# A change to a kernel

A Trainium2 kernel in Tile for eight cores. Each change is traced through the code before it is run; then its result is given, and at the end why.

## The reference

~~~python
import numpy as np
import jax
import jax.numpy as jnp
def _softmax(x, axis=-1):
    return jax.nn.softmax(x, axis=axis)
def _gelu(x):
    return jax.nn.gelu(x, approximate=True)
def _silu(x):
    return jax.nn.silu(x)
def _sigmoid(x):
    return jax.nn.sigmoid(x)
def _layernorm(x, axis=-1, eps=1e-05):
    m = jnp.mean(x, axis=axis, keepdims=True)
    v = jnp.var(x, axis=axis, keepdims=True)
    return (x - m) / jnp.sqrt(v + eps)
def _scatter_add(tgt, idx, src, axis=0):
    return tgt.at[idx].add(src)
def _segment_sum(src, seg, n):
    return jax.ops.segment_sum(src, seg, n)
kernel_name = 'mk_seq_postln_d1_jaxref_r8_7f11da'
def setup_float32(seed: int=0):
    np.random.seed(seed)
    _w = jnp.asarray
    def _L0_attn_setup():
        import jax, jax.numpy as jnp
        import numpy as np
        B, S, E, H = (2, 256, 256, 16)
        D = E // H
        NEG = -1e+30
        def alibi_slopes(n_heads):
            return jnp.asarray(2.0 ** (-8.0 * np.arange(1, n_heads + 1) / n_heads), dtype=jnp.float32)
        key = jax.random.key(0)
        ks = jax.random.split(key, 5)
        sc = 0.02
        return {'x': jax.random.normal(ks[0], (B, S, E), dtype=jnp.float32), 'Wq': jax.random.normal(ks[1], (E, E), dtype=jnp.float32) * sc, 'Wk': jax.random.normal(ks[2], (E, E), dtype=jnp.float32) * sc, 'Wv': jax.random.normal(ks[3], (E, E), dtype=jnp.float32) * sc, 'Wo': jax.random.normal(ks[4], (E, E), dtype=jnp.float32) * sc, 'bo': jnp.zeros((E,), dtype=jnp.float32)}
    _L0_attn_in = _L0_attn_setup()
    def _L0_ffn_setup():
        import jax, jax.numpy as jnp
        import numpy as np
        H = 256
        E = 64
        I = 64
        SI = 64
        TOP_K = 8
        B, T = (2, 64)
        key = jax.random.key(0)
        ks = jax.random.split(key, 8)
        s = 0.02
        return {'h': jax.random.normal(ks[0], (B, T, H), jnp.float32), 'gate_w': jax.random.normal(ks[1], (E, H), jnp.float32) * s, 'gu_w': jax.random.normal(ks[2], (E, 2 * I, H), jnp.float32) * s, 'dp_w': jax.random.normal(ks[3], (E, H, I), jnp.float32) * s, 'sh_gate_w': jax.random.normal(ks[4], (SI, H), jnp.float32) * s, 'sh_up_w': jax.random.normal(ks[5], (SI, H), jnp.float32) * s, 'sh_down_w': jax.random.normal(ks[6], (H, SI), jnp.float32) * s, 'sh_gate1_w': jax.random.normal(ks[7], (1, H), jnp.float32) * s}
    _L0_ffn_in = _L0_ffn_setup()
    _d = {'L0_attn_x': _L0_attn_in['x'], 'L0_attn_Wq': _L0_attn_in['Wq'], 'L0_attn_Wk': _L0_attn_in['Wk'], 'L0_attn_Wv': _L0_attn_in['Wv'], 'L0_attn_Wo': _L0_attn_in['Wo'], 'L0_attn_bo': _L0_attn_in['bo'], 'L0_ffn_gate_w': _L0_ffn_in['gate_w'], 'L0_ffn_gu_w': _L0_ffn_in['gu_w'], 'L0_ffn_dp_w': _L0_ffn_in['dp_w'], 'L0_ffn_sh_gate_w': _L0_ffn_in['sh_gate_w'], 'L0_ffn_sh_up_w': _L0_ffn_in['sh_up_w'], 'L0_ffn_sh_down_w': _L0_ffn_in['sh_down_w'], 'L0_ffn_sh_gate1_w': _L0_ffn_in['sh_gate1_w']}
    _x0 = _d['L0_attn_x']
    _d['L0_attn_x'] = jax.random.normal(jax.random.fold_in(jax.random.key(0), 1), (4, 512, 256), dtype=_x0.dtype)
    del _x0
    return _d
def reference_float32(L0_attn_x, L0_attn_Wq, L0_attn_Wk, L0_attn_Wv, L0_attn_Wo, L0_attn_bo, L0_ffn_gate_w, L0_ffn_gu_w, L0_ffn_dp_w, L0_ffn_sh_gate_w, L0_ffn_sh_up_w, L0_ffn_sh_down_w, L0_ffn_sh_gate1_w):
    def _L0_attn_ref(x, Wq, Wk, Wv, Wo, bo):
        import jax, jax.numpy as jnp
        import numpy as np
        B, S, E, H = (2, 256, 256, 16)
        D = E // H
        NEG = -1e+30
        def alibi_slopes(n_heads):
            return jnp.asarray(2.0 ** (-8.0 * np.arange(1, n_heads + 1) / n_heads), dtype=jnp.float32)
        b, s, e = x.shape
        q = (x @ Wq).reshape(b, s, H, D).transpose(0, 2, 1, 3)
        k = (x @ Wk).reshape(b, s, H, D).transpose(0, 2, 1, 3)
        v = (x @ Wv).reshape(b, s, H, D).transpose(0, 2, 1, 3)
        scores = jnp.einsum('bhqd,bhkd->bhqk', q, k)
        i = jnp.arange(s)[:, None]
        j = jnp.arange(s)[None, :]
        causal = j <= i
        scores = jnp.where(causal[None, None], scores, NEG)
        bias = alibi_slopes(H)[:, None, None] * (j - i).astype(jnp.float32)
        scores = scores + bias[None]
        scores = scores / jnp.sqrt(jnp.float32(D))
        w = jax.nn.softmax(scores, axis=-1)
        ctx = jnp.einsum('bhqk,bhkd->bqhd', w, v).reshape(b, s, e)
        return ctx @ Wo + bo
    def _L0_ffn_ref(h, gate_w, gu_w, dp_w, sh_gate_w, sh_up_w, sh_down_w, sh_gate1_w):
        import jax, jax.numpy as jnp
        import numpy as np
        H = 256
        E = 64
        I = 64
        SI = 64
        TOP_K = 8
        B, T = (2, 64)
        Bb, Tt, Hh = h.shape
        x = h.reshape(Bb * Tt, Hh)
        N = x.shape[0]
        logits = x @ gate_w.T
        topv, topi = jax.lax.top_k(logits, TOP_K)
        rw = jax.nn.softmax(topv.astype(jnp.float32), axis=-1).astype(x.dtype)
        W = jnp.zeros((N, E), x.dtype).at[jnp.arange(N)[:, None], topi].set(rw)
        gu = jnp.einsum('nh,eih->nei', x, gu_w)
        gate, up = (gu[..., :I], gu[..., I:])
        inter = jax.nn.silu(gate) * up
        inter_w = inter * W[:, :, None]
        out = jnp.einsum('nei,ehi->nh', inter_w, dp_w)
        sh_inter = jax.nn.silu(x @ sh_gate_w.T) * (x @ sh_up_w.T)
        sh_out = sh_inter @ sh_down_w.T
        sh_g = jax.nn.sigmoid(x @ sh_gate1_w.T)
        out = out + sh_g * sh_out
        return out.reshape(Bb, Tt, Hh)
    x = L0_attn_x
    x = _layernorm(x + _L0_attn_ref(x, L0_attn_Wq, L0_attn_Wk, L0_attn_Wv, L0_attn_Wo, L0_attn_bo), axis=-1)
    x = _layernorm(x + _L0_ffn_ref(x, L0_ffn_gate_w, L0_ffn_gu_w, L0_ffn_dp_w, L0_ffn_sh_gate_w, L0_ffn_sh_up_w, L0_ffn_sh_down_w, L0_ffn_sh_gate1_w), axis=-1)
    return x
def setup_inputs():
    return {k: jnp.asarray(v).astype(jnp.bfloat16) for k, v in setup_float32(0).items()}
def reference(**inputs):
    out = reference_float32(**{k: v.astype(jnp.float32) for k, v in inputs.items()})
    return jax.tree.map(lambda v: v.astype(jnp.bfloat16), out)
~~~

## The kernel

This version passes the check below.

~~~python
import random
from contextlib import ExitStack
import numpy as np
import ml_dtypes
import concourse.bass as bass
from concourse import mybir
BF = mybir.dt.bfloat16
F32 = mybir.dt.float32
AF = mybir.ActivationFunctionType
OP = mybir.AluOpType
GROUPS = [list(range(8))]
def input_shard_spec():
    batch = ("core_a", "core_b")
    every = ("core_a", "core_b", "hbm")
    return {
        "L0_attn_x": (batch, None, None),
        "L0_ffn_gu_w": (every, None, None),
        "L0_ffn_dp_w": (every, None, None),
    }
def _split3(a):
    out = []
    rest = np.asarray(a, np.float32)
    for _ in range(3):
        p = rest.astype(ml_dtypes.bfloat16)
        out.append(p)
        rest = rest - p.astype(np.float32)
    return out
def _constants():
    bf = ml_dtypes.bfloat16
    slopes = (2.0 ** (-8.0 * np.arange(1, 17) / 16)).astype(np.float32)
    ident = np.eye(128).astype(bf)
    place = np.zeros((5, 4, 4, 32), bf)
    for g in range(4):
        for r in range(4):
            for n, p in enumerate(_split3(slopes[4 * g + r:4 * g + r + 1])):
                place[0, g, r, 16 + n] = place[1, g, r, 19 + n] = place[4, g, r, 22 + n] = 1
                place[2, g, r, 22 + n] = place[3, g, r, 16 + n] = place[3, g, r, 19 + n] = p[0]
    value = np.zeros((5, 2, 384), bf)
    j = np.arange(512)
    value[0, :, :256] = (j % 128).reshape(2, 256).astype(bf)
    value[1, :, :256] = (j - j % 128).reshape(2, 256).astype(bf)
    value[2, :, :256] = value[3, :, 256:] = 1
    value[4, :, 256:] = (-2.0 * np.arange(256)).reshape(2, 128).astype(bf)
    aug = np.concatenate([place.reshape(5, 512), value.reshape(5, 768)], axis=1)
    jl, ql = np.arange(128)[:, None], np.arange(64)[None, :]
    mask = np.stack([(jl <= 2 * ql + p) for p in range(2)], axis=1).astype(bf)
    q, j = np.arange(128)[:, None], np.arange(512)[None, :]
    hide = np.stack([np.where(j <= 256 + 2 * q + p, 0.0, -1e30) for p in range(2)], axis=1).astype(np.float32)
    return ident, np.ascontiguousarray(aug), np.ascontiguousarray(mask), np.ascontiguousarray(hide)
class Buf:
    def __init__(self, ring):
        self.ring, self.users, self.t = ring, [], None
class Task:
    def __init__(self, opts, emit, deps, alloc, uses, rank, ready, lat):
        self.opts, self.emit, self.deps, self.allocs, self.rank, self.ready, self.lat = opts, emit, deps, alloc, rank, ready, lat
        self.succ, self.done, self.on = [], None, None
        for d in deps:
            d.succ.append(self)
        for b in alloc:
            b.users.append(self)
        for b in uses:
            b.users.append(self)
class Planner:
    CROSS = 0.16
    def __init__(self, rings, free):
        self.tasks, self.rings, self.free = [], rings, free
        self.filler, self.warm_until = None, 0.0
    def add(self, opts, emit, deps=(), alloc=(), uses=(), rank=0.0, ready=0.0, lat=0.0):
        t = Task(opts, emit, [d for d in deps if d is not None], list(alloc), list(uses), rank, ready, lat)
        self.tasks.append(t)
        return t
    def plan(self, seed, spread):
        rng = random.Random(seed)
        rank = {}
        for n, t in enumerate(reversed(self.tasks)):
            rank[t] = max([t.rank + spread * rng.uniform(-1, 1)] + [rank[u] for u in t.succ]) + min(t.opts.values())
        waits = {t: len(t.deps) for t in self.tasks}
        owners = {r: [] for r in self.rings}
        free = dict(self.free)
        done, on, order = {}, {}, []
        pool = {e: [] for e in free}
        def open_(t):
            for e in t.opts:
                r = t.ready
                for d in t.deps:
                    if not (e == "PE" and on[d] == "PE"):
                        r = max(r, done[d] + d.lat + (0.08 if on[d] == e else self.CROSS))
                    else:
                        r = max(r, done[d])
                pool[e].append((t, r))
        for t in self.tasks:
            if not waits[t]:
                open_(t)
        while len(order) < len(self.tasks):
            best = None
            for e in free:
                cand, t0 = [], None
                for t, r in pool[e]:
                    taken = {}
                    for b in t.allocs:
                        n, own = self.rings[b.ring], owners[b.ring]
                        k = taken[b.ring] = taken.get(b.ring, 0) + 1
                        if len(own) + k > n:
                            old = own[len(own) + k - 1 - n]
                            if any(u not in done for u in old.users):
                                r = None
                                break
                            r = max([r] + [done[u] + self.CROSS for u in old.users])
                    if r is None:
                        continue
                    st = max(r, free[e])
                    if len(t.opts) > 1 and any(max(r, free[o]) + d + 0.001 < st + t.opts[e] for o, d in t.opts.items() if o != e):
                        continue
                    cand.append((st, t))
                    if t0 is None or st < t0:
                        t0 = st
                if t0 is None or (best and t0 >= best[0]):
                    continue
                st, t = max((c for c in cand if c[0] <= t0 + 0.04), key=lambda c: rank[c[1]])
                best = (t0, st, e, t)
            _, st, e, t = best
            on[t], done[t] = e, st + t.opts[e]
            free[e] = done[t]
            for b in t.allocs:
                owners[b.ring].append(b)
            for o in t.opts:
                pool[o] = [c for c in pool[o] if c[0] is not t]
            order.append((t, e, st))
            for u in t.succ:
                waits[u] -= 1
                if not waits[u]:
                    open_(u)
        return max(done.values()), order
    def run(self, seeds, spread):
        _, order = min((self.plan(n, spread if n else 0.0) for n in seeds), key=lambda p: p[0])
        busy = None
        for t, e, st in order:
            if e == "PE":
                if busy is not None and st < self.warm_until:
                    self.filler(int((st - busy - 0.05) / 0.07))
                busy = st + t.opts[e]
            t.emit(e)
def kernel(tc, ins, outs):
    nc = tc.nc
    out = outs[0]
    ident_d, aug_d, mask_d, hide_d = (nc.inline_tensor(a, name=n) for a, n in zip(_constants(), ("c_id", "c_aug", "c_mask", "c_hide")))
    x = ins["L0_attn_x"]
    wd = [nc.dram_tensor(f"w_route{b}", [65, 128], BF) for b in range(2)]
    with tc.sbuf_pool(name="keep", bufs=1) as kp, tc.sbuf_pool(name="work", bufs=3) as wp:
        ident = kp.tile([128, 128], BF, name="ident")
        xf = kp.tile([128, 4, 256], BF, name="xf")
        xo = kp.tile([128, 2, 256], BF, name="xo")
        aug = kp.tile([128, 1280], BF, name="aug")
        zw = kp.tile([128, 128], BF, name="zw")
        nc.vector.memset(zw[:], 0.0)
        nc.vector.memset(aug[:], 0.0)
        mask = kp.tile([128, 64], BF, name="mask")
        wq = kp.tile([128, 2, 256], BF, name="wq")
        wk = kp.tile([128, 2, 256], BF, name="wk")
        wv = kp.tile([128, 2, 256], BF, name="wv")
        wo = kp.tile([128, 2, 256], BF, name="wo")
        bo = kp.tile([1, 256], BF, name="bo")
        gun = kp.tile([128, 4, 2, 256], BF, name="gun")
        dpn = kp.tile([128, 2, 8, 64], BF, name="dpn")
        gwn = kp.tile([65, 256], BF, name="gwn")
        shn = kp.tile([128, 256], BF, name="shn")
        sdn = kp.tile([128, 2, 64], BF, name="sdn")
        def wload(eng, t, n):
            eng.dma_start(out=t[:], in_=ins["L0_attn_" + n].rearrange("(k p) e -> p k e", p=128))
        gu = ins["L0_ffn_gu_w"].rearrange("(k two) (g i) h -> two i k g h", two=2, g=2)
        dpv = ins["L0_ffn_dp_w"].rearrange("e (t p) i -> p t e i", p=128)
        xv = x[0].rearrange("(b p two) e -> p b two e", two=2, p=128)
        xb = x[0].rearrange("(h b p) e -> h p b e", h=2, p=128)
        nc.sync.dma_start(out=xf[:, 0:2], in_=xb[0])
        nc.scalar.dma_start(out=ident[:], in_=ident_d[:, :])
        wload(nc.sync, wk, "Wk")
        wload(nc.scalar, wq, "Wq")
        nc.scalar.dma_start(out=aug[0:5, :], in_=aug_d[:, :])
        nc.sync.dma_start(out=xf[:, 2:4], in_=xb[1])
        for g in range(2):
            for e2 in range(2):
                nc.sync.dma_start(out=gun[64 * e2:64 * e2 + 64, :, g, :], in_=gu[e2][:, :, g, :])
        wload(nc.sync, wv, "Wv")
        for t in range(2):
            nc.sync.dma_start(out=dpn[:, t], in_=dpv[:, t])
        par = nc.gpsimd.partition_id() % 2
        nc.gpsimd.dma_start(out=mask[:], in_=mask_d[:, bass.ds(par, 1), :].rearrange("p o e -> p (o e)"))
        nc.gpsimd.dma_start(out=xo[:], in_=xv[:, :, bass.ds(par, 1), :].rearrange("p b o e -> p b (o e)"))
        wload(nc.gpsimd, wo, "Wo")
        nc.gpsimd.dma_start(out=sdn[:], in_=ins["L0_ffn_sh_down_w"].rearrange("(t p) i -> p t i", p=128))
        nc.gpsimd.dma_start(out=gwn[0:64, :], in_=ins["L0_ffn_gate_w"][:, :])
        nc.gpsimd.dma_start(out=gwn[64:65, :], in_=ins["L0_ffn_sh_gate1_w"][:, :])
        nc.gpsimd.dma_start(out=bo[:], in_=ins["L0_attn_bo"][:].unsqueeze(0))
        nc.gpsimd.dma_start(out=shn[0:64, :], in_=ins["L0_ffn_sh_gate_w"][:, :])
        nc.gpsimd.dma_start(out=shn[64:128, :], in_=ins["L0_ffn_sh_up_w"][:, :])
        wqs = kp.tile([128, 2, 16, 32], BF, name="wqs")
        wks = kp.tile([128, 2, 16, 32], BF, name="wks")
        vaug = kp.tile([128, 4, 16, 17], BF, name="vaug")
        ones1 = kp.tile([1, 128], BF, name="ones1")
        mhalf = kp.tile([128, 1], F32, name="mhalf")
        pa = [kp.tile([128, 512], BF, name=f"pa{i}") for i in range(8)]
        pb = [kp.tile([128, 2, 256], BF, name=f"pb{i}") for i in range(8)]
        xT = kp.tile([128, 2, 512], BF, name="xT")
        xoT = kp.tile([128, 2, 256], BF, name="xoT")
        kqs = [kp.tile([128, 2, 384], BF, name=f"kqs{g}") for g in range(4)]
        mine = [kp.tile([128, 512], BF, name=f"mine{k}") for k in range(4)]
        mdp = [kp.tile([128, 512], BF, name=f"mdp{k}") for k in range(2)]
        every = [kp.tile([128, 8, 512], BF, name=f"every{k}") for k in range(4)]
        edp = [kp.tile([128, 8, 512], BF, name=f"edp{k}") for k in range(2)]
        x1 = [kp.tile([128, 256], F32, name=f"x1_{b}") for b in range(2)]
        x1T = [kp.tile([128, 2, 128], BF, name=f"x1T{b}") for b in range(2)]
        gwT = kp.tile([128, 2, 65], BF, name="gwT")
        shT = kp.tile([128, 2, 128], BF, name="shT")
        sdT = kp.tile([128, 256], BF, name="sdT")
        wb = [kp.tile([128, 32, 128], BF, name=f"wb{b}") for b in range(2)]
        wsh = [kp.tile([128, 128], BF, name=f"wsh{b}") for b in range(2)]
        h2s = [kp.tile([128, 128], BF, name=f"h2s{b}") for b in range(2)]
        ybuf = [kp.tile([128, 256], BF, name=f"ybuf{b}") for b in range(2)]
        yall = [kp.tile([128, 8, 256], BF, name=f"yall{b}") for b in range(2)]
        good = [kp.tile([128, 16], BF, name=f"good{b}") for b in range(2)]
        mood = kp.tile([128, 2], F32, name="mood")
        moods = kp.tile([128, 16], F32, name="moods")
        total = kp.tile([1, 1], mybir.dt.int32, name="total")
        sumf = kp.tile([1, 1], F32, name="sumf")
        onec = kp.tile([128, 1], F32, name="onec")
        hide = kp.tile([128, 512], F32, name="hide")
        with (
            tc.psum_pool(name="ps", bufs=1) as pp,
            ExitStack() as stack,
        ):
            cc = stack.enter_context(tc.collective(replica_groups=GROUPS, shared_outs=[e[:] for e in every + edp + yall + [moods]], sems=9))
            ysem = 6
            eng = {"DVE": nc.vector, "ACT": nc.scalar, "POOL": nc.gpsimd}
            RB = {"S": 6, "PA": 8, "PB": 8}
            pl = Planner(RB, {"PE": 11.5, "ACT": 12.4, "DVE": 11.7, "POOL": 17.1, "DMA": 17.8, "SP": 17.0})
            add = pl.add
            def cp(e, o, i):
                if e == "ACT":
                    nc.scalar.copy(o, i)
                else:
                    eng[e].tensor_copy(o, i)
            def misc(shape, dt=F32):
                return pp.tile(shape, dt, name="s", bufs=6)
            def bank(shape):
                return pp.tile(shape, F32, name="s", bufs=6)
            def av_tile(b):
                return pp.tile([128, 512], F32, name=f"av{b}", bufs=1)
            av0, av1 = av_tile(0), av_tile(1)
            av = [t[:, 0:272].rearrange("p (h d) -> p h d", d=17) for t in (av0, av1)]
            started = [False, False]
            def warm(t, n, start):
                for _ in range(n):
                    nc.tensor.matmul(t, zw[:], zw[:], start=start, stop=True, skip_group_check=True)
            pl.filler, pl.warm_until = lambda n: warm(av1[:, 384:512], n, False), 36.0
            def through(pe, pe_emit, shape, dt, opts, evac, deps=(), edeps=(), ready=0.0, eready=0.0, rank=0.0):
                buf = Buf("S")
                def first(e):
                    buf.t = misc(shape, dt)
                    pe_emit(buf.t)
                t1 = add({"PE": pe}, first, deps, alloc=[buf], ready=ready, rank=rank)
                return add(opts, lambda e: evac(e, buf.t), [t1, *edeps], uses=[buf], ready=eready, rank=rank)
            def strip_copy(dst, src, opts, rdy):
                def emit(e):
                    cp(e, dst[:, :, :, 0:16], src[:].rearrange("p k (h d) -> p k h d", d=16))
                return add(opts, emit, ready=rdy)
            wks_t = strip_copy(wks, wk, {"DVE": 0.202}, 11.8)
            wqs_t = strip_copy(wqs, wq, {"ACT": 0.48}, 12.2)
            def x_transpose(hf):
                def pe(t):
                    for kt in range(2):
                        for b in range(2):
                            nc.tensor.transpose(t[:, kt, 128 * b:128 * b + 128], xf[:, 2 * hf + b, 128 * kt:128 * kt + 128], ident[:])
                return through(0.43 - 0.15 * hf, pe, [128, 2, 256], BF, {"ACT": 0.478} if hf else {"DVE": 0.331}, lambda e, t: cp(e, xT[:, :, 256 * hf:256 * hf + 256], t[:]), ready=11.5 + 1.8 * hf, rank=160 if hf else 165)
            xt = [x_transpose(hf) for hf in range(2)]
            def own_columns(hf):
                def emit(e):
                    nc.vector.tensor_copy(xoT[:, :, 128 * hf:128 * hf + 128], xT[:, :, 256 * hf:256 * hf + 256][:, :, bass.ds(dpar, 128, 2)])
                return add({"DVE": 0.202}, emit, [xt[hf]], rank=160 if hf else 165)
            xot = [own_columns(hf) for hf in range(2)]
            st_t = {}
            def strips(g, hf, rank):
                def pe(t):
                    nc.tensor.matmul(t[:], aug[:, 128 * g:128 * g + 128], aug[:, 512 + 384 * hf:896 + 384 * hf], start=True, stop=False, skip_group_check=True)
                    for kt in range(2):
                        nc.tensor.matmul(t[:, 0:256], wks[:, kt, 4 * g:4 * g + 4, :].rearrange("p h d -> p (h d)"), xT[:, kt, 256 * hf:256 * hf + 256], start=False, stop=True, skip_group_check=True)
                    for kt in range(2):
                        nc.tensor.matmul(t[:, 256:384], wqs[:, kt, 4 * g:4 * g + 4, :].rearrange("p h d -> p (h d)"), xoT[:, kt, 128 * hf:128 * hf + 128], start=False, stop=True, skip_group_check=True)
                st_t[g, hf] = through(0.6 if g + hf else 0.8, pe, [128, 384], F32, {"DVE": 0.47, "ACT": 0.37}, lambda e, t: cp(e, kqs[g][:, hf, :], t[:]), [xt[hf], xot[hf], wks_t, wqs_t], rank=rank, ready=12.4)
            for hf in range(2):
                for g in range(4):
                    strips(g, hf, 157 - 4 * g if hf else (164, 163, 158.6, 158.5)[g])
            def v_proj(b):
                def pe(t):
                    for kt in range(2):
                        nc.tensor.matmul(t[:], xT[:, kt, 128 * b:128 * b + 128], wv[:, kt, :], start=kt == 0, stop=kt == 1)
                return through(0.27, pe, [128, 256], F32, {"DVE": 0.331, "ACT": 0.27}, lambda e, t: cp(e, vaug[:, b, :, 0:16], t[:].rearrange("p (h d) -> p h d", d=16)), [xt[b // 2]], ready=15.95)
            vp_t = [v_proj(b) for b in range(4)]
            def share(n, pe, dst, all_, sem, ready, rank):
                t = through(0.28, pe, [128, 512], BF, {"DVE": 0.331, "ACT": 0.478}, lambda e, t: cp(e, dst[:], t[:]), ready=ready, rank=rank)
                def send(e):
                    inc = cc.remote_dma_broadcast_einops(all_[:], dst[:], remote_sem=cc.sems[sem], repeat="R p f -> S p R f")
                    cc.wait_inc(cc.sems[sem], inc, acquire=[all_[:]])
                s = add({"POOL": 0.06}, send, [t], rank=rank)
                return add({"DMA": 2.92}, lambda e: None, [s], lat=0.8, rank=rank)
            def gu_pe(k):
                def pe(t):
                    for g in range(2):
                        for kt in range(2):
                            c = (2 * g + kt) * 128
                            nc.tensor.transpose(t[:, c:c + 128], gun[:, k, g, 128 * kt:128 * kt + 128], ident[:])
                return pe
            def dp_pe(m):
                def pe(t):
                    for i in range(2):
                        for kt in range(2):
                            c = (2 * i + kt) * 128
                            nc.tensor.transpose(t[:, c:c + 128], dpn[:, kt, 4 * m + 2 * i:4 * m + 2 * i + 2, :].rearrange("p e i -> p (e i)"), ident[:])
                return pe
            ag = [share("gu", gu_pe(k), mine[k], every[k], k, (15.6, 18.6, 21.5, 24.4)[k], 163 - k) for k in range(4)]
            agd = [share("dp", dp_pe(m), mdp[m], edp[m], 4 + m, 27.3 + 2.9 * m, 159 - m) for m in range(2)]
            exps, av_t, ctr = [], [[], []], [0, 0]
            def score(s, col, g, r, kb, q0, q1):
                k, q = kqs[g][32 * r:32 * r + 32, kb // 2, :], kqs[g][32 * r:32 * r + 32, q0 // 128, :]
                c = 256 + q0 % 128
                nc.tensor.matmul(s[:, col:col + q1 - q0], k[:, 128 * (kb % 2):128 * (kb % 2) + 128], q[:, c:c + q1 - q0], start=True, stop=True)
            def av_mm(b, h, lhsT, kb):
                nc.tensor.matmul(av[b][:, h, :], lhsT, vaug[:, kb, h, :], start=not started[b], stop=True, skip_group_check=True)
                started[b] = True
            QR = ((0, 1), (2, 3))
            HR = ((0, 1, 2, 3),)
            def interleaved(parts):
                for step in zip(*parts):
                    for a in step:
                        score(*a)
            def heads(g, rs, rank):
                sb, pb_ = [Buf("S") for _ in rs], [Buf("PA") for _ in rs]
                def scores(e):
                    parts = []
                    for i, r in enumerate(rs):
                        sb[i].t = bank([128, 512])
                        pb_[i].t = pa[ctr[0] % 8]
                        ctr[0] += 1
                        parts.append([(sb[i].t, 64, g, r, 3, 192, 256)] + [(sb[i].t, 128 + 128 * n, g, r, kb, 128, 256) for n, kb in enumerate((2, 1, 0))])
                    interleaved(parts)
                def exp_emit(i):
                    return lambda e: nc.scalar.activation(pb_[i].t[:, 64:], sb[i].t[:, 64:512], AF.Exp, scale=0.25)
                def mask_emit(i):
                    def emit(e):
                        dg = pb_[i].t[:].rearrange("p (c e) -> p c e", e=64)[:, 1:3, :]
                        eng[e].tensor_tensor(dg, dg, mask[:].unsqueeze(1).broadcast_to([128, 2, 64]), op=OP.mult)
                    return emit
                def values(i):
                    def emit(e):
                        for n, kb in enumerate((3, 2, 1, 0)):
                            av_mm(1, 4 * g + rs[i], pb_[i].t[:, 128 * n:128 * n + 128], kb)
                    return emit
                s = add({"PE": 0.34}, scores, [st_t[g, 0], st_t[g, 1]], alloc=sb + pb_, rank=rank)
                for i in range(len(rs)):
                    t = add({"ACT": 0.425}, exp_emit(i), [s], uses=[sb[i], pb_[i]], rank=rank)
                    exps.append(t)
                    t = add({"DVE": 0.135, "POOL": 0.385}, mask_emit(i), [t], uses=[pb_[i]], rank=rank)
                    av_t[1].append(add({"PE": 0.14}, values(i), [t, *vp_t], uses=[pb_[i]], rank=rank))
            def quads(gs, rs, b, rank):
                sb, pb_ = [Buf("S") for _ in rs], [Buf("PB") for _ in rs]
                def scores(e):
                    parts = []
                    for i, r in enumerate(rs):
                        sb[i].t = bank([128, 512])
                        pb_[i].t = pb[ctr[1] % 8]
                        ctr[1] += 1
                        parts.append([])
                        for j in range(2):
                            parts[i].append((sb[i].t, 256 * j + 64, gs[j], r, 2 * b + 1, 128 * b + 64, 128 * b + 128))
                            parts[i].append((sb[i].t, 256 * j + 128, gs[j], r, 2 * b, 128 * b, 128 * b + 128))
                    interleaved(parts)
                def exp_emit(i):
                    return lambda e: nc.scalar.activation(pb_[i].t[:, :, 64:], sb[i].t[:].rearrange("p (j c) -> p j c", j=2)[:, :, 64:256], AF.Exp, scale=0.25)
                def mask_emit(i):
                    def emit(e):
                        dg = pb_[i].t[:].rearrange("p j (c e) -> p j c e", e=64)[:, :, 1:3, :]
                        eng[e].tensor_tensor(dg, dg, mask[:].unsqueeze(1).unsqueeze(1).broadcast_to([128, 2, 2, 64]), op=OP.mult)
                    return emit
                def values(i):
                    def emit(e):
                        for j in range(2):
                            h = 4 * gs[j] + rs[i]
                            av_mm(b, h, pb_[i].t[:, j, 128:256], 2 * b)
                            av_mm(b, h, pb_[i].t[:, j, 0:128], 2 * b + 1)
                    return emit
                s = add({"PE": 0.31}, scores, [st_t[g, b] for g in gs], alloc=sb + pb_, rank=rank)
                for i in range(len(rs)):
                    t = add({"ACT": 0.37}, exp_emit(i), [s], uses=[sb[i], pb_[i]], rank=rank)
                    exps.append(t)
                    t = add({"DVE": 0.202, "POOL": 0.625}, mask_emit(i), [t], uses=[pb_[i]], rank=rank)
                    av_t[b].append(add({"PE": 0.14}, values(i), [t, *vp_t[2 * b:2 * b + 2]], uses=[pb_[i]], rank=rank))
            for n, gs in enumerate(((0, 1), (2, 3))):
                for rs in QR:
                    quads(gs, rs, 0, 160 - 3 * n - 0.1 * rs[0])
            for g in range(4):
                for rs in HR:
                    heads(g, rs, 152.5 - 4 * g - 0.1 * rs[0])
            def transposed(n, pe, shape, part, evac, dur):
                return through(0.14, pe, shape, BF, {"DVE": dur, "ACT": dur + 0.07}, evac, ready=18.6, rank=100)
            def gw_pe(t):
                for kt in range(2):
                    nc.tensor.transpose(t[:, kt, 0:65], gwn[:, 128 * kt:128 * kt + 128], ident[0:65, 0:65])
            def sh_pe(t):
                for kt in range(2):
                    nc.tensor.transpose(t[:, kt, :], shn[:, 128 * kt:128 * kt + 128], ident[:])
            def sd_pe(t):
                for kt in range(2):
                    nc.tensor.transpose(t[:, 128 * kt:128 * kt + 128], sdn[:, kt, :], ident[:])
            gw_t = transposed("gw", gw_pe, [128, 2, 66], 128, lambda e, t: cp(e, gwT[:], t[:, :, 0:65]), 0.132)
            sh_t = transposed("sh", sh_pe, [128, 2, 128], 128, lambda e, t: cp(e, shT[:], t[:]), 0.198)
            sd_t = transposed("sd", sd_pe, [64, 256], 64, lambda e, t: cp(e, sdT[64:128, :], t[:]), 0.198)
            def layernorm(src, deps, rank, outs_, uses=()):
                st = wp.tile([128, 6], F32, name="st", bufs=4)
                mv = wp.tile([128, 2], F32, name="mv", bufs=4)
                ve = wp.tile([128, 1], F32, name="ve", bufs=4)
                rs = wp.tile([128, 1], F32, name="rs", bufs=4)
                t = add({"DVE": 0.331}, lambda e: nc.vector.bn_stats(st[:], src()), deps, uses=uses, rank=rank)
                t = add({"DVE": 0.075}, lambda e: nc.vector.bn_aggr(mv[:], st[:]), [t], rank=rank)
                t = add({"DVE": 0.07}, lambda e: nc.vector.tensor_scalar(ve[:], mv[:, 1:2], 1e-5, None, op0=OP.add), [t], rank=rank)
                t = add({"POOL": 0.505}, lambda e: nc.gpsimd.tensor_tensor(rs[:], ve[:], mhalf[:], op=OP.pow), [t], rank=rank)
                return [
                    add({"DVE": d}, lambda e, o=o: nc.vector.tensor_scalar(o, src(), mv[:, 0:1], rs[:], op0=OP.subtract, op1=OP.mult), [t], uses=uses, rank=rank + k)
                    for o, d, k in outs_
                ]
            x1t, x1t_t = [None, None], [None, None]
            def post_attention(b, rank):
                rz = wp.tile([128, 16], F32, name="rz", bufs=2)
                ctx = wp.tile([128, 256], BF, name="ctx", bufs=2)
                ctxT = wp.tile([128, 256], BF, name="ctxT", bufs=2)
                x1b = wp.tile([128, 256], BF, name="x1b", bufs=2)
                ob = {}
                rz_of[b] = rz
                t = rz_t[b] = add({"DVE": 0.165}, lambda e: nc.vector.reciprocal(rz[:], av[b][:, :, 16]), av_t[b], rank=rank)
                ctx_t = add({"DVE": 0.335}, lambda e: nc.vector.tensor_tensor(ctx[:].rearrange("p (h d) -> p h d", d=16), av[b][:, :, 0:16], rz[:].unsqueeze(2).broadcast_to([128, 16, 16]), op=OP.mult), [t], rank=rank)
                def pe(t):
                    for kt in range(2):
                        nc.tensor.transpose(t[:, 128 * kt:128 * kt + 128], ctx[:, 128 * kt:128 * kt + 128], ident[:])
                c = through(0.14, pe, [128, 256], BF, {"DVE": 0.198, "ACT": 0.27}, lambda e, t: cp(e, ctxT[:], t[:]), [ctx_t], rank=rank)
                def res_emit(e):
                    ob[0] = av_tile(b)[:, 0:256]
                    nc.tensor.matmul(ob[0], ident[:], xo[:, b, :], start=True, stop=False, skip_group_check=True)
                    nc.tensor.matmul(ob[0], ones1[:], bo[:], start=False, stop=False, skip_group_check=True)
                def o_emit(e):
                    for kt in range(2):
                        nc.tensor.matmul(ob[0], ctxT[:, 128 * kt:128 * kt + 128], wo[:, kt, :], start=False, stop=kt == 1, skip_group_check=True)
                o = add({"PE": 0.27}, res_emit, [ctx_t], rank=rank - 1, ready=18.5)
                o = add({"PE": 0.27}, o_emit, [c, o], rank=rank)
                n, x1t[b] = layernorm(lambda: ob[0], [o], rank, [(x1b[:], 0.452, 0), (x1[b][:], 0.452, -8)])
                def pe2(t):
                    for kt in range(2):
                        nc.tensor.transpose(t[:, 128 * kt:128 * kt + 128], x1b[:, 128 * kt:128 * kt + 128], ident[:])
                x1t_t[b] = through(0.14, pe2, [128, 256], BF, {"DVE": 0.198, "ACT": 0.27}, lambda e, t: cp(e, x1T[b][:].rearrange("p k q -> p (k q)"), t[:]), [n], rank=rank)
                return x1t[b]
            wb_t = [[None, None], [None, None]]
            wsh_t = [None, None]
            def router(b, rank):
                def tile(n, shape, dt=F32):
                    return wp.tile(shape, dt, name=n, bufs=2)
                def v(d, fn, deps, k=0.0):
                    return add({"DVE": d}, lambda e: fn(), deps, rank=rank + k)
                def pe(t):
                    for kt in range(2):
                        nc.tensor.matmul(t[:], x1T[b][:, kt, :], gwT[:, kt, :], start=kt == 0, stop=kt == 1)
                lg, m8, nm, th = tile("lg", [128, 65]), tile("m8", [128, 8]), tile("nm", [128, 1]), tile("th", [128, 65])
                lr, mk, den, e1 = tile("lr", [128, 64]), tile("mk", [128, 64]), tile("den", [128, 64]), tile("e1", [128, 64])
                e2, sm, rd, w = tile("e2", [128, 64]), tile("sm", [128, 1]), tile("rd", [128, 1]), tile("w", [128, 65], BF)
                wT = tile("wT", [65, 128], BF)
                t_lg = through(0.09, pe, [128, 65], F32, {"DVE": 0.132}, lambda e, t: nc.vector.tensor_copy(lg[:], t[:]), [x1t_t[b], gw_t], rank=rank)
                t_m = v(0.135, lambda: nc.vector.max(m8[:], lg[:, 0:64]), [t_lg])
                t_n = v(0.07, lambda: nc.vector.tensor_scalar(nm[:], m8[:, 0:1], -0.5, None, op0=OP.mult), [t_m])
                t_th = add({"ACT": 0.24}, lambda e: nc.scalar.activation(th[:, 0:64], lg[:, 0:64], AF.Tanh, bias=nm[:], scale=0.5), [t_n], rank=rank)
                t_sg = add({"ACT": 0.1}, lambda e: nc.scalar.activation(th[:, 64:65], lg[:, 64:65], AF.Tanh, scale=0.5), [t_lg], rank=rank - 2)
                t_lr = v(0.135, lambda: nc.vector.match_replace(lr[:], m8[:], lg[:, 0:64], -3.0e38), [t_m])
                t_mk = v(0.135, lambda: nc.vector.tensor_tensor(mk[:], lr[:], lg[:, 0:64], op=OP.not_equal), [t_lr])
                t_d = v(0.102, lambda: nc.vector.tensor_scalar(den[:], th[:, 0:64], -1.0, 1.0, op0=OP.mult, op1=OP.add), [t_th])
                t_d = v(0.469, lambda: nc.vector.reciprocal(den[:], den[:]), [t_d])
                t_e = v(0.135, lambda: nc.vector.scalar_tensor_tensor(e1[:], th[:, 0:64], 1.0, mk[:], op0=OP.add, op1=OP.mult), [t_th, t_mk])
                t_e = v(0.135, lambda: nc.vector.scalar_tensor_tensor(e2[:], e1[:], 1.0, den[:], op0=OP.mult, op1=OP.mult, accum_out=sm[:]), [t_e, t_d])
                t_r = v(0.075, lambda: nc.vector.reciprocal(rd[:], sm[:]), [t_e])
                t_ws = add({"POOL": 0.151}, lambda e: nc.gpsimd.tensor_scalar(w[:, 64:65], th[:, 64:65], 0.5, 0.5, op0=OP.mult, op1=OP.add), [t_sg], rank=rank)
                t_w = v(0.163, lambda: nc.vector.tensor_scalar(w[:, 0:64].rearrange("p (two k r) -> p r k two", two=2, k=4), e2[:].rearrange("p (r k two) -> p r k two", two=2, k=4), rd[:], None, op0=OP.mult), [t_r])
                t_wT = through(0.07, lambda t: nc.tensor.transpose(t[:], w[:], ident[:]), [65, 128], BF, {"DVE": 0.131, "ACT": 0.17}, lambda e, t: cp(e, wT[:], t[:]), [t_w, t_ws], rank=rank)
                t_wd = add({"SP": 0.06}, lambda e: nc.sync.dma_start(out=wd[b][:, :], in_=wT[:]), [t_wT], rank=rank, lat=2.2)
                def spread(e, c):
                    for e2_ in range(2):
                        src = wd[b][32 * e2_ + 16 * c:32 * e2_ + 16 * c + 16, :].rearrange("n t -> (n t)")
                        nc.sync.dma_start(out=wb[b][64 * e2_:64 * e2_ + 64, 16 * c:16 * c + 16, :].rearrange("p n t -> p (n t)"), in_=src.unsqueeze(0).broadcast_to([64, 2048]))
                last = t_wd
                for c in range(2):
                    last = add({"SP": 0.1}, lambda e, c=c: spread(e, c), [last], rank=rank, lat=1.2)
                    wb_t[b][c] = add({"DMA": 1.5}, lambda e: None, [last], lat=1.0, rank=rank)
                wsh_t[b] = add({"SP": 0.1}, lambda e: nc.sync.dma_start(out=wsh[b][64:128, :], in_=wd[b][64:65, :].broadcast_to([64, 128])), [last], lat=2.0)
            acc, pend, acc_t = [None, None], {}, [[], []]
            def experts(b, u, rank, ctx_t, silu_ok):
                k, r0 = u // 4, 2 * (u % 4)
                gb = Buf("S")
                sg, h1, h2 = {}, {}, {}
                def gu(e):
                    gb.t = bank([128, 2, 2, 128])
                    for j in range(2):
                        for g in range(2):
                            for kt in range(2):
                                c = (2 * g + kt) * 128
                                nc.tensor.matmul(gb.t[:, j, g, :], every[k][:, r0 + j, c:c + 128], x1T[b][:, kt, :], start=kt == 0, stop=kt == 1)
                def silu(e):
                    sg[0] = wp.tile([128, 2, 128], BF, name="sg", bufs=6)
                    nc.scalar.activation(sg[0][:], gb.t[:, :, 0, :], AF.Silu)
                def mul(e):
                    h1[0] = wp.tile([128, 2, 128], BF, name="h1", bufs=32)
                    nc.vector.tensor_tensor(h1[0][:], sg[0][:], gb.t[:, :, 1, :], op=OP.mult)
                def weight(e):
                    h2[0] = wp.tile([128, 2, 128], BF, name="h2", bufs=32)
                    eng[e].tensor_tensor(h2[0][:], h1[0][:], wb[b][:, 8 * k + r0:8 * k + r0 + 2, :], op=OP.mult)
                def down(e):
                    first = acc[b] is None
                    if first:
                        acc[b] = av_tile(b)
                    for j in range(2):
                        nc.tensor.matmul(acc[b][:, 0:256], h2[0][:, j, :], edp[k // 2][:, r0 + j, 256 * (k % 2):256 * (k % 2) + 256], start=first and j == 0, stop=False, skip_group_check=True)
                t = add({"PE": 0.53}, gu, [x1t_t[b], ag[k], *silu_ok], alloc=[gb], rank=rank)
                t = add({"ACT": 0.27}, silu, [t, *silu_ok], uses=[gb], rank=rank)
                t = add({"DVE": 0.335}, mul, [t], uses=[gb], rank=rank)
                t = add({"DVE": 0.202, "POOL": 0.63}, weight, [t, wb_t[b][k // 2]], rank=rank)
                acc_t[b].append(add({"PE": 0.27}, down, [t, ctx_t, agd[k // 2]], rank=rank))
            def shared_expert(b, rank, ctx_t, silu_ok):
                gb = Buf("S")
                sg = wp.tile([128, 128], BF, name="sgs", bufs=2)
                h1 = wp.tile([128, 128], BF, name="h1s", bufs=2)
                def gu(e):
                    gb.t = bank([128, 128])
                    for kt in range(2):
                        nc.tensor.matmul(gb.t[:], shT[:, kt, :], x1T[b][:, kt, :], start=kt == 0, stop=kt == 1)
                def down(e):
                    first = acc[b] is None
                    if first:
                        acc[b] = av_tile(b)
                    nc.tensor.matmul(acc[b][:, 0:256], h2s[b][:], sdT[:], start=first, stop=False, skip_group_check=True)
                t = add({"PE": 0.14}, gu, [x1t_t[b], sh_t, *silu_ok], alloc=[gb], rank=rank)
                t = add({"ACT": 0.16}, lambda e: nc.scalar.activation(sg[64:128, :], gb.t[0:64, :], AF.Silu), [t, *silu_ok], uses=[gb], rank=rank)
                t = add({"DVE": 0.2}, lambda e: nc.vector.tensor_tensor(h1[64:128, :], sg[64:128, :], gb.t[64:128, :], op=OP.mult), [t], uses=[gb], rank=rank)
                t = add({"DVE": 0.135}, lambda e: nc.vector.tensor_tensor(h2s[b][64:128, :], h1[64:128, :], wsh[b][64:128, :], op=OP.mult), [t, wsh_t[b]], rank=rank)
                acc_t[b].append(add({"PE": 0.14}, down, [t, ctx_t, sd_t], rank=rank))
            ov = out.rearrange("n (b p two) e -> b p n (two e)", b=2, two=2)
            def finish_block(b, rank):
                y = wp.tile([128, 256], F32, name="y", bufs=2)
                t = add({"DVE": 0.335}, lambda e: nc.vector.tensor_tensor(y[:], acc[b][:, 0:256], x1[b][:], op=OP.add), acc_t[b] + [x1t[b]], rank=rank)
                (t,) = layernorm(lambda: y[:], [t], rank, [(ybuf[b][:], 0.2, 0)])
                def send(e):
                    inc = cc.remote_dma_broadcast_einops(yall[b][:], ybuf[b][:], remote_sem=cc.sems[ysem + b], repeat="R p f -> S p R f")
                    cc.wait_inc(cc.sems[ysem + b], inc, acquire=[yall[b][:]])
                t = add({"POOL": 0.06}, send, [t], rank=rank)
                add({"SP": 0.06}, lambda e: nc.sync.dma_start(out=ov[b], in_=yall[b][:].rearrange("p (n two) e -> p n (two e)", two=2)), [t], ready=0, rank=rank)
            def judge():
                ts = []
                for b in range(2):
                    def inside(e, b=b):
                        z = rz_of[b]
                        nc.vector.tensor_scalar(good[b][:], z[:], 1e-20, None, op0=OP.is_ge)
                        nc.vector.scalar_tensor_tensor(good[b][:], z[:], 1e20, good[b][:], op0=OP.is_le, op1=OP.mult, accum_out=mood[:, b:b + 1])
                    ts.append(add({"DVE": 0.27}, inside, [rz_t[b]], rank=20))
                def send(e):
                    inc = cc.remote_dma_broadcast_einops(moods[:].rearrange("p (r f) -> p r f", r=8), mood[:], remote_sem=cc.sems[8], repeat="R p f -> S p R f")
                    cc.wait_inc(cc.sems[8], inc, acquire=[moods[:]])
                t = add({"POOL": 0.06}, send, ts, rank=20)
                t = add({"DMA": 0.3}, lambda e: None, [t], lat=3.0, rank=20)
                t = through(0.1, lambda t: nc.tensor.matmul(t[:], onec[:], moods[:], start=True, stop=True), [1, 16], F32, {"DVE": 0.1}, lambda e, t: nc.vector.reduce_sum(sumf[:], t[:], axis=mybir.AxisListType.X), [t], rank=5)
                add({"POOL": 0.1}, lambda e: nc.gpsimd.tensor_copy(total[:], sumf[:]), [t], rank=5)
            rz_of, rz_t = [None, None], [None, None]
            ctx_t = [post_attention(0, 156), post_attention(1, 90)]
            judge()
            router(0, 85)
            router(1, 80)
            for b in range(2):
                for u in range(16):
                    experts(b, u, 40 - 20 * b - u, ctx_t[b], exps)
                shared_expert(b, 40 - 20 * b - 8, ctx_t[b], exps)
                finish_block(b, 45 - 35 * b)
            with tc.manual_schedule(engines={mybir.EngineType.PE, mybir.EngineType.Activation, mybir.EngineType.Pool, mybir.EngineType.DVE}):
                dpar = nc.vector.partition_id() % 2
                nc.vector.memset(wks[:, :, :, 16:32], 0.0)
                nc.vector.memset(wqs[:, :, :, 16:32], 0.0)
                nc.vector.memset(vaug[:, :, :, 16:17], 1.0)
                nc.vector.memset(ones1[:], 1.0)
                nc.vector.memset(onec[:], 1.0)
                nc.vector.memset(mhalf[:], -0.5)
                nc.vector.memset(sdT[0:64, :], 0.0)
                for t in h2s:
                    nc.vector.memset(t[0:64, :], 0.0)
                for t in pa:
                    nc.vector.memset(t[:, 0:64], 0.0)
                for t in pb:
                    nc.vector.memset(t[:, :, 0:64], 0.0)
                warm(av1[:, 384:512], 22, True)
                pl.run(range(1), 4.0)
                within = nc.values_load(total[:], min_val=0, max_val=32768)
            stack.close()
            def at_once(opts, emit, *args, **kw):
                emit(next(iter(opts)))
            def attention_with_max(b):
                av[b], started[b], n = av_tile(b)[:, 0:272].rearrange("p (h d) -> p h d", d=17), False, 256 * b + 256
                for h in range(16):
                    row = kqs[h // 4][32 * (h % 4):32 * (h % 4) + 32]
                    s, pT = misc([128, n]), misc([128, n], BF)
                    sm = wp.tile([128, n], F32, name=f"sm{b}", bufs=2)
                    mx = wp.tile([128, 1], F32, name="mx", bufs=2)
                    p = wp.tile([128, n], BF, name=f"p{b}", bufs=2)
                    pTs = wp.tile([128, n], BF, name=f"pT{b}", bufs=2)
                    for hf in range(b + 1):
                        nc.tensor.matmul(s[:, 256 * hf:256 * hf + 256], row[:, b, 256:384], row[:, hf, 0:256], start=True, stop=True)
                    nc.vector.tensor_tensor(sm[:], s[:], hide[:, 512 - n:512], op=OP.add)
                    nc.vector.reduce_max(mx[:], sm[:], axis=mybir.AxisListType.X)
                    nc.vector.tensor_scalar(mx[:], mx[:], -0.25, None, op0=OP.mult)
                    nc.scalar.activation(p[:], sm[:], AF.Exp, bias=mx[:], scale=0.25)
                    for kb in range(n // 128):
                        nc.tensor.transpose(pT[:, 128 * kb:128 * kb + 128], p[:, 128 * kb:128 * kb + 128], ident[:])
                    nc.vector.tensor_copy(pTs[:], pT[:])
                    for kb in range(n // 128):
                        av_mm(b, h, pTs[:, 128 * kb:128 * kb + 128], kb)
            with tc.If(within < 32768):
                add, ysem = at_once, 0
                acc[:] = [None, None]
                with tc.collective(replica_groups=GROUPS, shared_outs=[e[:] for e in yall], sems=2) as cc:
                    side = nc.gpsimd.partition_id() % 2
                    nc.gpsimd.dma_start(out=hide[:], in_=hide_d[:, bass.ds(side, 1), :].rearrange("p o e -> p (o e)"))
                    for b in range(2):
                        attention_with_max(b)
                        post_attention(b, 0)
                        router(b, 0)
                        for u in range(16):
                            experts(b, u, 0, None, [])
                        shared_expert(b, 0, None, [])
                        finish_block(b, 0)
~~~

## The check

Each version is built for the chip and then run in the instruction-level simulator with its race detector on. The run must end, and the outputs must be finite and agree with the reference within bounds. A version can fail by a data race, a semaphore race, a deadlock, NaN or inf, wrong values, a read of memory that it has not written, or a refusal by the build. The simulator fills memory that was never written with NaN and refuses most reads of bytes that still belong to an earlier tile. Tile gives a tile its slot at its first write; tiles of one tag take their slots in the order in which the code first writes them, while other ready work may be reordered; a deadlock over slots is found when the kernel is built.

## Change 1, to the kernel above

~~~diff
--- before.py
+++ after.py
@@ -222,6 +222,8 @@
         moods = kp.tile([128, 16], F32, name="moods")
         total = kp.tile([1, 1], mybir.dt.int32, name="total")
         sumf = kp.tile([1, 1], F32, name="sumf")
+        ln50 = kp.tile([128, 1], F32, name="ln50")
+        nc.vector.memset(ln50[:], 50.0)
         onec = kp.tile([128, 1], F32, name="onec")
         hide = kp.tile([128, 512], F32, name="hide")
         with (
@@ -343,7 +345,7 @@
                         parts.append([(sb[i].t, 64, g, r, 3, 192, 256)] + [(sb[i].t, 128 + 128 * n, g, r, kb, 128, 256) for n, kb in enumerate((2, 1, 0))])
                     interleaved(parts)
                 def exp_emit(i):
-                    return lambda e: nc.scalar.activation(pb_[i].t[:, 64:], sb[i].t[:, 64:512], AF.Exp, scale=0.25)
+                    return lambda e: nc.scalar.activation(pb_[i].t[:, 64:], sb[i].t[:, 64:512], AF.Exp, scale=0.25, bias=ln50[:])
                 def mask_emit(i):
                     def emit(e):
                         dg = pb_[i].t[:].rearrange("p (c e) -> p c e", e=64)[:, 1:3, :]
@@ -374,7 +376,7 @@
                             parts[i].append((sb[i].t, 256 * j + 128, gs[j], r, 2 * b, 128 * b, 128 * b + 128))
                     interleaved(parts)
                 def exp_emit(i):
-                    return lambda e: nc.scalar.activation(pb_[i].t[:, :, 64:], sb[i].t[:].rearrange("p (j c) -> p j c", j=2)[:, :, 64:256], AF.Exp, scale=0.25)
+                    return lambda e: nc.scalar.activation(pb_[i].t[:, :, 64:], sb[i].t[:].rearrange("p (j c) -> p j c", j=2)[:, :, 64:256], AF.Exp, scale=0.25, bias=ln50[:])
                 def mask_emit(i):
                     def emit(e):
                         dg = pb_[i].t[:].rearrange("p j (c e) -> p j c e", e=64)[:, :, 1:3, :]
~~~

### Trace

1. Hunk 1 adds `ln50`, an SBUF tile [128, 1] F32 in `kp` with its own name, written by `nc.vector.memset(ln50[:], 50.0)`. Hunk 2 adds `bias=ln50[:]` to the Exp in `heads`, which reads PSUM tag "s" and writes `pa`. Hunk 3 does the same in `quads`, writing `pb`. No semaphore, tag or shape changes.

2. Is the operand legal and written first? The Trainium skill's ScalarE page gives `out = func(scale * in + bias)` with bias as a [128,1] pointer operand, and allows PSUM input. The memset covers all 128 partitions and precedes every Exp in program order. Tile tracks its tiles' RAW dependencies, so ACT waits for DVE. The kernel already uses this form in `bias=nm[:]`. The tile adds 4 bytes before padding, small growth.

3. Does Exp overflow? e^50 is about 5.18e21. The score is q·k + slope·(j − 2·index), with scale 0.25. q·k is below a few units, because the weights have std 0.02. The largest positive bias is an unmasked future key inside a 128-key block: slope 0.707, distance about 127, giving 0.25·90 = 22.5. The exponent is about 73, or 5e31, finite in BF16 and F32, whose limit is near 3.4e38. The mask then multiplies it by 0 and gives 0. No inf·0 arises.

4. Do the sums survive? Each causal row includes j = q or nearby, so its sum is about 1 up to a few hundred, times 5.18e21: 5e21 to 2e24 in fp32 PSUM. `nc.vector.reciprocal(rz[:], av[b][:, :, 16])` gives about 2e-22 down to 5e-25, well above subnormals. The context is numerator times `rz`, and e^50 cancels. The first-pass attention is therefore still right.

5. The guard does not cancel. `judge` tests `z >= 1e-20`, then `z <= 1e20`. Here z is about 2e-22 at most, so the first comparison gives 0, and the second, multiplied by it, also gives 0. `mood` is 0 in both columns. The passing total is 128 partitions × 16 columns × 16 heads = 32768; now it is 0 on all cores. `moods` is broadcast to every core, so every core sees 0 < 32768 and enters `tc.If(within < 32768)`. None is left out of the collective.

6. Is the fallback correct? `add, ysem = at_once, 0` rebinds the names that the helper closures read, and `cc` is rebound too. `at_once` emits immediately and returns None; the dependency lists are ignored, and Tile schedules this part. `layernorm` still returns lists of two and one, so the unpackings hold. DMA placeholder tasks emit nothing.

7. First trip, b=0, h=0: n=256; `s` takes one matmul of 128×256 from `kqs[0]`, and `hide[:, 256:512]` allows 256+j ≤ 256+2q+p, hence j ≤ 2q+p. Last trip, b=1, h=15: n=512, two matmuls fill one 2 KiB bank, and the hide columns 0..511 allow j ≤ 256+2q+p. Subtracting 0.25·max keeps Exp at 1 or less. `hide` is loaded inside the branch before use. `kqs`, `vaug`, `every`, `edp`, `xo`, `gwT`, `shT` and `sdT` remain in `kp`.

8. PSUM: `started[b]` becomes False, so h=0, kb=0 clears the bank's bits. Later heads overwrite their own 17 columns on first touch and then add. `acc[:] = [None, None]` makes the next accumulation start afresh. `av_tile(b)` is rotated in write order: context, residual, experts, each read before the next is written. The "s" tiles of one head are two of six slots.

9. Could a peer write `yall` while the first pass still stores it to `out`? The second `tc.collective` names `yall` in `shared_outs`, and the first is closed by `stack.close()`. The collective's ready signals gate peers' sends; the entry code is not printed. `wait_inc(..., acquire=[yall[b][:]])` orders the local read. Its two semaphores are indices 0 and 1, matching `ysem + b`. Both stores to `out` carry correct values and are tracked accesses.

10. Weighing: the certain effect is that the guard fails and the safe path runs on all eight cores. That path recomputes attention with a row maximum and should give reference values. The riskiest access is the second remote write of `yall`, closed by the new collective over `shared_outs` as far as the lines show. The forecast is a pass.

Verdict before the run: it passes the check (chance of passing: 80 in 100).

### Result

The version passed the check.

## Why change 1 passed

A near version produced NaN or inf:

~~~text
concourse.bass_interp.WorkerFailure: Worker process crashed during simulation: 1 (exit code 1), 2 (exit code 1), 3 (exit code 1), 4 (exit code 1), 5 (exit code 1), 6 (exit code 1), 7 (exit code 1), 8 (exit code 1)
Worker 1 raised bass_rust.NonfiniteError: dt.float32@s_371_set+64:[[512, 128], [256, 2], [1, 192]]_acted has 16422 nonfinite elements, 33.41064453125%
(The other workers' errors are in this exception's `raised`, and on stderr.)
~~~

From that version to this one:

~~~diff
--- before.py
+++ after.py
@@ -223,4 +223,6 @@
         total = kp.tile([1, 1], mybir.dt.int32, name="total")
         sumf = kp.tile([1, 1], F32, name="sumf")
+        ln50 = kp.tile([128, 1], F32, name="ln50")
+        nc.vector.memset(ln50[:], 50.0)
         onec = kp.tile([128, 1], F32, name="onec")
         hide = kp.tile([128, 512], F32, name="hide")
@@ -344,5 +346,5 @@
                     interleaved(parts)
                 def exp_emit(i):
-                    return lambda e: nc.scalar.activation(pb_[i].t[:, 64:], sb[i].t[:, 64:512], AF.Exp, scale=900.0)
+                    return lambda e: nc.scalar.activation(pb_[i].t[:, 64:], sb[i].t[:, 64:512], AF.Exp, scale=0.25, bias=ln50[:])
                 def mask_emit(i):
                     def emit(e):
@@ -375,5 +377,5 @@
                     interleaved(parts)
                 def exp_emit(i):
-                    return lambda e: nc.scalar.activation(pb_[i].t[:, :, 64:], sb[i].t[:].rearrange("p (j c) -> p j c", j=2)[:, :, 64:256], AF.Exp, scale=900.0)
+                    return lambda e: nc.scalar.activation(pb_[i].t[:, :, 64:], sb[i].t[:].rearrange("p (j c) -> p j c", j=2)[:, :, 64:256], AF.Exp, scale=0.25, bias=ln50[:])
                 def mask_emit(i):
                     def emit(e):
~~~

It could most easily break at the Exp, which takes no row maximum in the first pass. The new call is `AF.Exp, scale=0.25, bias=ln50[:]`. The largest pre-mask bias is a future key at j − 2·index = 127 under slope 2^-0.5: 89.8, times 0.25 is 22.5, plus 50 is 72.5. Even with a small q·k, e^72.5 is about 3e31, under the fp32 and BF16 limit near 3.4e38 (exponent 88.7). The mask therefore multiplies a finite value by 0, and `reciprocal(rz[:], ...)` cancels e^50.

The near version's `scale=900.0` passes 88.7 for any score above about 0.099. Its message names pattern `[256, 2], [1, 192]` at +64, the `[:, :, 64:256]` slice in `quads`: 16422 of 128·2·192 = 49152 elements, 33.41%. It stopped there, before any guard could act.

The rule, from code arithmetic, is that every Exp output must be finite before masking. The guard reads only `rz`: here of the order of 2e-22 at most, well below 1e-20, so `mood` is 0 and `within < 32768` holds on every core. The fallback, with its row maximum, then rewrites `out`. That the arm was taken follows from the code; no printed run line shows it.

The trace in hindsight. Steps 3 to 5 decided it: a finite Exp, a cancelling factor, and a guard whose absolute bounds do not cancel. Recounted: e^50 = 5.18e21, 0.25·0.707·127 = 22.5, e^73 = 5e31, 128·16·16 = 32768; all hold. The "about 2e-22 at most" of step 5 is loose: global row 0 keeps only key 0, so its sum is e^(0.25·q·k) and can fall somewhat below 1. The margin of about fifty to 1e-20 covers that.

Step 9 rested on a guess, "The collective's ready signals gate peers' sends"; the entry code is left out. Its other leg is sound: `wait_inc` executes nothing by itself, but `acquire=[yall[b][:]]` makes the later store wait for the count, inside the arm too. The pass settles in the simulator that the build accepts the bias operand and that no race over `yall` was reported; it settles nothing about the chip.

To carry over. When a change adds a constant to a softmax exponent, bound the largest exponent before masking against fp32's limit, then follow the scaled denominator into every absolute threshold and check the branch that threshold opens.
